# A change to a kernel

A Trainium2 kernel in Tile for eight cores. Each change is traced through the code before it is run; then its result is given, and at the end why.

## The inputs

From the reference program:

~~~python
kernel_name = 'mk_sandwich_d2_jaxref_r8_afba7b'
~~~

The reference program's inputs, by name, type and shape, before any split over the cores:

~~~text
L0_attn_embeddings: bfloat16 [16, 256, 128]
L0_attn_guidance_trajectories: bfloat16 [64, 128]
L0_ffn_gate_w: bfloat16 [8, 128]
L0_ffn_gate_b: bfloat16 [8]
L0_ffn_w1: bfloat16 [8, 512, 128]
L0_ffn_b1: bfloat16 [8, 512]
L0_ffn_w2: bfloat16 [8, 128, 512]
L0_ffn_b2: bfloat16 [8, 128]
L1_attn_w_q: bfloat16 [1024, 128]
L1_attn_w_kv: bfloat16 [128, 128]
L1_attn_w_out: bfloat16 [128, 1024]
L1_attn_ln_g: bfloat16 [128]
L1_attn_ln_b: bfloat16 [128]
L1_attn_lno_g: bfloat16 [128]
L1_attn_lno_b: bfloat16 [128]
L1_ffn_w1_w: bfloat16 [512, 128]
L1_ffn_w1_s: bfloat16 [512]
L1_ffn_w2_w: bfloat16 [512, 128]
L1_ffn_w2_s: bfloat16 [512]
L1_ffn_h1_w: bfloat16 [512, 512]
L1_ffn_h1_s: bfloat16 [512]
L1_ffn_h2_w: bfloat16 [512, 512]
L1_ffn_h2_s: bfloat16 [512]
L1_ffn_w3_w: bfloat16 [128, 512]
L1_ffn_w3_s: bfloat16 [128]
~~~

## The kernel

This version passes the check below. Parts that the changes do not touch are left out, as marked.

~~~python
import numpy as np
from concourse import mybir, bass
from concourse.replica_groups import CoreAddress, get_dma_mask_from_physical, logical_to_physical_core_id
F32 = mybir.dt.float32
BF = mybir.dt.bfloat16
U32 = mybir.dt.uint32
I32 = mybir.dt.int32
A = mybir.AluOpType
AF = mybir.ActivationFunctionType
AX = mybir.AxisListType.X
P = 128
EPS = 1e-5
LIMIT = 64.0 * 75.0 ** 2
def input_shard_spec():
    return {"L0_attn_embeddings": (("core_a", "core_b", "hbm"), None, None)}
def _band():
    S, W = 256, 8
    m = np.zeros((S, S), np.float32)
    for pos in range(1, S):
        w = min(pos, W)
        for k in range(W):
            idx = pos - W + k
            if idx < 0:
                continue
            j = k - (W - w)
            m[pos, idx] = np.float32(0.1) + np.float32(0.9) * np.float32(j) / np.float32(max(w - 1, 1)) if w > 1 else 0.1
    return m
def _consts():
    b = _band()
    return np.concatenate([b[0:P, 0:P].T, b[P:2 * P, 0:P].T, b[P:2 * P, P:2 * P].T], axis=1).astype(np.float32)
def _route(arm):
    base = arm.logical - arm.logical % 8
    root = logical_to_physical_core_id(base, arm.node_id_4)
    addr = CoreAddress.from_physical(root)
    masks = {r: get_dma_mask_from_physical(logical_to_physical_core_id(base + r, arm.node_id_4), root) for r in range(1, 8)}
    return addr.pnc, addr.rid, masks
def kernel(tc, ins, outs):
# ... lines 38 to 44 left out
    with ExitStack() as st:
        wp = st.enter_context(tc.sbuf_pool(name="wp", bufs=1))
        hpool = st.enter_context(tc.sbuf_pool(name="hpool", bufs=3))
        psh = [st.enter_context(tc.psum_pool(name=f"ps{h}", bufs=4)) for h in range(2)]
        def W(shape, name, dt=F32):
            return wp.tile(shape, dt, name=name)
        def PS(h, shape, name, dt=F32):
            return psh[h].tile(shape, dt, name=f"{name}_{h}", tag=f"one{h}")
# ... lines 53 to 66 left out
        epsb = W([P, 1], "epsb")
# ... lines 68 to 71 left out
        nc.vector.memset(ones_f[:], 1.0)
        def warm(n, h=0):
            wps = PS(h, [P, 512], "wps")
            for _ in range(n):
                tc.keep_in_program_order(nc.tensor.matmul(wps[:], lhsT=wrm[:, 0:P], rhs=wrm[:], start=True, stop=True))
# ... lines 77 to 85 left out
        idb = W([P, P], "idb", BF)
        nc.gpsimd.tensor_copy(out=idb[:], in_=IDt[:])
        ID = IDt[:]
# ... lines 89 to 98 left out
        def bcast(n, name):
            t = W([P, n], f"bc_{name}", BF)
            nc.gpsimd.dma_start(out=t[:], in_=ins[name][:].partition_broadcast(P))
            return t
        lnog, lnob = bcast(P, "L1_attn_lno_g"), bcast(P, "L1_attn_lno_b")
# ... lines 104 to 146 left out
        gt_ps = PS(0, [P, 64], "gt_ps")
        nc.tensor.transpose(out=gt_ps[:], in_=gh[:], identity=IDt[0:64, 0:64])
        ghT = W([P, 64], "ghT")
        nc.vector.tensor_copy(out=ghT[:], in_=gt_ps[:])
# ... lines 151 to 154 left out
        woC = W([P, 8, P], "woC", BF)
        fw1T = W([P, 512], "fw1T", BF)
        fw2T = W([P, 512], "fw2T", BF)
        fh1T = W([P, 4, 512], "fh1T", BF)
        fh2T = W([P, 4, 512], "fh2T", BF)
        fw3T = W([P, 4, P], "fw3T", BF)
        def gate_setup():
            gws = W([8, 1], "gws")
            nc.vector.reduce_sum(out=gws[:], in_=gw_b[:], axis=AX)
            gwc = W([8, P], "gwc")
            nc.vector.tensor_scalar(out=gws[:], in0=gws[:], scalar1=1.0 / P, scalar2=None, op0=A.mult)
            nc.vector.tensor_scalar(out=gwc[:], in0=gw_b[:], scalar1=gws[:, 0:1], scalar2=None, op0=A.subtract)
            gw_ps = PS(1, [P, 8], "gw_ps")
            nc.tensor.transpose(out=gw_ps[:], in_=gwc[:], identity=IDt[0:8, 0:8])
            nc.vector.tensor_copy(out=gwT[:], in_=gw_ps[:])
            mt_ps = PS(1, [P, 64], "mt_ps", BF)
            nc.tensor.transpose(out=mt_ps[:], in_=misc[:], identity=idb[0:64, 0:64])
            nc.vector.tensor_copy(out=mT[:], in_=mt_ps[:])
            nc.vector.memset(mcol[:, 0:1], 1.0 / P)
# ... lines 174 to 176 left out
        def mean_setup():
            mp = PS(0, [P, 12], "mp")
            for c in range(8):
                nc.tensor.matmul(mp[:, c:c + 1], lhsT=won[:, c * P:(c + 1) * P], rhs=mcol[:, 0:1], start=True, stop=True)
            for c in range(4):
                nc.tensor.matmul(mp[:, 8 + c:9 + c], lhsT=w3n[:, c * P:(c + 1) * P], rhs=mcol[:, 1:2], start=True, stop=True)
            nc.scalar.copy(out=wmean[:], in_=mp[:])
        def late_setup():
            for s in range(2):
                nc.gpsimd.tensor_copy(out=wkkT[:, 64 * s:64 * s + 64], in_=wkvT[:, 0, 0:64])
            nc.gpsimd.tensor_tensor(out=f3[:], in0=fw3R[:], in1=s3bc[:].unsqueeze(1).to_broadcast([P, 4, P]), op=A.mult)
            nc.gpsimd.tensor_tensor(out=fw1T[:], in0=fw1R[:, 0, :], in1=s1bc[:], op=A.mult)
            nc.gpsimd.tensor_tensor(out=fw2T[:], in0=fw2R[:, 0, :], in1=s2bc[:], op=A.mult)
            for wT, wR, sc in ((fh1T, fh1R, sh1bc), (fh2T, fh2R, sh2bc)):
                for c in range(4):
                    nc.gpsimd.tensor_tensor(out=wT[:, c, :], in0=wR[:, c, :], in1=sc[:], op=A.mult)
        def center_setup():
            nc.gpsimd.tensor_tensor(out=woC[:], in0=woT[:], in1=wmean[:, 0:8].unsqueeze(2).to_broadcast([P, 8, P]), op=A.subtract)
            nc.gpsimd.tensor_tensor(out=fw3T[:], in0=f3[:], in1=wmean[:, 8:12].unsqueeze(2).to_broadcast([P, 4, P]), op=A.subtract)
        nmax = W([1, 1], "nmax")
        kones = W([P, 1], "kones", BF)
        nc.vector.memset(kones[:], 1.0)
        def norm_setup():
            g2 = W([P, 2], "qg2")
            nc.gpsimd.tensor_tensor(out=g2[:], in0=mT[:, 32:34], in1=mT[:, 32:34], op=A.mult)
            g3 = W([P, 2], "qg3")
            nc.gpsimd.tensor_scalar(out=g3[:, 0:1], in0=g2[:, 0:1], scalar1=1.125, scalar2=None, op0=A.mult)
            nc.gpsimd.tensor_scalar(out=g3[:, 1:2], in0=g2[:, 1:2], scalar1=9.0, scalar2=None, op0=A.mult)
            wcol = W([P, 1], "wcol", BF)
            nc.gpsimd.tensor_tensor(out=wcol[:], in0=g3[:, 0:1], in1=g3[:, 1:2], op=A.add)
            sq = [wp.tile([P, 512], BF, name=f"wsq{k}", tag=f"TP0{k}01") for k in range(2)]
            for k in range(2):
                nc.gpsimd.tensor_tensor(out=sq[k][:], in0=wqT[:, 0, k * 512:(k + 1) * 512], in1=wqT[:, 0, k * 512:(k + 1) * 512], op=A.mult)
            G.update(wcol=wcol, wsq=sq)
        km = W([1, 2], "kmax")
        def query_mm():
            G["qn"] = qn = PS(1, [1, P], "qn")
            wcol, sq = G["wcol"], G["wsq"]
            for k in range(2):
                for j in range(8):
                    nc.tensor.matmul(qn[:, k * 64:(k + 1) * 64], lhsT=wcol[:], rhs=sq[k][:].rearrange("p (h j e) -> p j h e", h=8, j=8)[:, j], start=(j == 0), stop=(j == 7))
        def query_max():
            qh = W([1, 16], "qh")
            nc.vector.reduce_sum(out=qh[:], in_=G["qn"][:].rearrange("p (h e) -> p h e", e=8), axis=AX)
            nc.vector.reduce_max(out=nmax[:], in_=qh[:], axis=AX)
        def key_norm(h):
            kn = PS(0, [1, 256], f"kn{h}")
            nc.tensor.matmul(kn[:], lhsT=kones[:], rhs=H[h]["ks"][:], start=True, stop=True)
            nc.vector.reduce_max(out=km[:, h:h + 1], in_=kn[:], axis=AX)
        def check_norms():
            bd = W([1, 2], "bnd", I32)
            nc.gpsimd.tensor_scalar(out=bd[:], in0=km[:], scalar1=nmax[:, 0:1], scalar2=LIMIT, op0=A.mult, op1=A.is_le)
            safe = W([1, 1], "safe", I32)
            nc.gpsimd.tensor_tensor(out=safe[:], in0=bd[:, 0:1], in1=bd[:, 1:2], op=A.mult)
            return safe
        def exact_attention():
            with tc.For_i(0, 8, 1) as c:
                for h in range(2):
                    d = H[h]
                    kT, qT, v, aT = d["kT"], d["qT"], d["v"], d["aT"]
                    for t in range(2):
                        n = (t + 1) * P
                        qc = W([P, P], f"xq{t}{h}", BF)
                        nc.vector.tensor_copy(out=qc[:].unsqueeze(1), in_=qT[:, bass.ds(c, 1), t * P:(t + 1) * P])
                        sp = [PS(h, [P, 256], f"xsp{s}") for s in range(2)]
                        for s in range(2):
                            nc.tensor.matmul(sp[s][:, 0:n], lhsT=qc[64 * s:64 * s + 64, :], rhs=kT[64 * s:64 * s + 64, 0:n], start=True, stop=True)
                        sm = hpool.tile([P, 2, 256], F32, name="xsm", tag="hU")
                        for s in range(2):
                            nc.vector.tensor_copy(out=sm[:, s, 0:n], in_=sp[s][:, 0:n])
                        nc.gpsimd.affine_select(out=sm[:, :, t * P:n], in_=sm[:, :, t * P:n], pattern=[[0, 2], [-1, P]], compare_op=A.is_ge, fill=-3.0e38, base=0, channel_multiplier=1)
                        mx = W([P, 2], f"xmx{t}{h}")
                        nc.vector.reduce_max(out=mx[:], in_=sm[:, :, 0:n], axis=AX)
                        nb = W([P, 2], f"xnb{t}{h}")
                        nc.vector.tensor_scalar(out=nb[:], in0=mx[:], scalar1=-1.0 / 64, scalar2=None, op0=A.mult)
                        sum_ = W([P, 2], f"xsum{t}{h}")
                        E = wp.tile([P, 2, 256], BF, name=f"xE{t}{h}", tag=f"TP0{t}0{h}")
                        for s in range(2):
                            nc.scalar.activation(out=E[:, s, 0:n], in_=sm[:, s, 0:n], func=AF.Exp, scale=1.0 / 64, bias=nb[:, s:s + 1], accum_out=sum_[:, s:s + 1])
                        ep = PS(h, [P, 2, 2, P], "xep", BF)
                        for s in range(2):
                            for k in range(t + 1):
                                nc.tensor.transpose(out=ep[:, s, k, :], in_=E[:, s, k * P:(k + 1) * P], identity=idb[:])
                        eT = wp.tile([P, 2, 2, P], BF, name=f"xeT{t}{h}", tag=f"TP0{t}1{h}")
                        nc.vector.tensor_copy(out=eT[:, :, 0:t + 1, :], in_=ep[:, :, 0:t + 1, :])
                        av = PS(h, [P, 2, 64], "xav")
                        for s in range(2):
                            for k in range(t + 1):
                                nc.tensor.matmul(av[:, s, :], lhsT=eT[:, s, k, :], rhs=v[:, k, 0:64], start=(k == 0), stop=(k == t))
                        rc = W([P, 2], f"xrc{t}{h}")
                        nc.vector.reciprocal(out=rc[:], in_=sum_[:])
                        a = W([P, 2, 64], f"xa{t}{h}", BF)
                        nc.vector.tensor_tensor(out=a[:], in0=av[:], in1=rc[:].unsqueeze(2).to_broadcast([P, 2, 64]), op=A.mult)
                        ap = PS(h, [P, P], "xap", BF)
                        nc.tensor.transpose(out=ap[:], in_=a[:].rearrange("p s e -> p (s e)"), identity=idb[:])
                        nc.vector.tensor_copy(out=aT[:, bass.ds(c, 1), t * P:(t + 1) * P], in_=ap[:].unsqueeze(1))
        b1T = lambda e, c: mT[:, e * 4 + c:e * 4 + c + 1]
        lng, lnb = mT[:, 32:33], mT[:, 33:34]
        H = [dict() for _ in range(2)]
        G = dict()
        def stats(srcs, name):
            n = len(srcs)
            mv = W([P, n, 2], f"{name}_mv")
            for t, s in enumerate(srcs):
                bs = W([P, 6], f"{name}_bs{t}")
                nc.vector.bn_stats(out=bs[:], in_=s)
                nc.vector.bn_aggr(out=mv[:, t, :], in_=bs[:])
            return mv
        def rsqrt(src, name, n=2, scale=1.0, bias=None):
            tmp = W([P, n], f"{name}_l")
            dst = W([P, n], f"{name}_r")
            nc.scalar.activation(out=tmp[:], in_=src, func=AF.Ln, scale=scale, bias=(epsb if bias is None else bias)[:, 0:1])
            nc.scalar.activation(out=dst[:], in_=tmp[:], func=AF.Exp, scale=-0.5)
            return dst
        def rsqrt_pool(src, name, eng=nc.vector, n=2, scale=None, eps=EPS):
            tmp = W([P, n], f"{name}_l")
            dst = W([P, n], f"{name}_r")
            if scale is None:
                eng.tensor_scalar(out=tmp[:], in0=src, scalar1=eps, scalar2=None, op0=A.add)
            else:
                eng.tensor_scalar(out=tmp[:], in0=src, scalar1=scale, scalar2=eps, op0=A.mult, op1=A.add)
            nc.gpsimd.tensor_tensor(out=dst[:], in0=tmp[:], in1=mhalf[:, 0:n], op=A.pow)
            return dst
        def shift(mv, r, prev, name, n):
            t = W([P, n], f"{name}_t")
            nc.gpsimd.tensor_tensor(out=t[:], in0=mv, in1=r, op=A.mult)
            c = W([P, n], f"{name}_c")
            if prev is None:
                nc.gpsimd.tensor_scalar(out=c[:], in0=t[:], scalar1=-1.0, scalar2=None, op0=A.mult)
            else:
                nc.gpsimd.tensor_tensor(out=c[:], in0=prev, in1=t[:], op=A.subtract)
            return c
        R4 = range(4)
        def stageA():
            S = lambda shape, name, dt=F32: W(shape, f"A{name}", dt)
            mv = stats([x[:, t, :] for t in R4], "A1")
            r = rsqrt(mv[:, :, 1], "A1", 4)
            u = S([P, 4, P], "u")
            for t in R4:
                nc.vector.tensor_scalar(out=u[:, t, :], in0=x[:, t, :], scalar1=mv[:, t, 0:1], scalar2=r[:, t:t + 1], op0=A.subtract, op1=A.mult)
            dT = PS(1, [P, 4, P], "dT")
            df = PS(0, [P, 4, P], "df")
            for t in R4:
                last = t % 2 == 1
                nc.tensor.matmul(dT[:, t, :], lhsT=u[:, t, :], rhs=Dm[:], start=True, stop=last)
                if not last:
                    nc.tensor.matmul(dT[:, t, 127:128], lhsT=u[0:1, t + 1, :], rhs=Eb[:, 127:128], start=False, stop=True)
            for t in R4:
                last = t % 2 == 1
                nc.tensor.matmul(df[:, t, :], lhsT=Dm[:], rhs=u[:, t, :], start=True, stop=last)
                if not last:
                    nc.tensor.matmul(df[:, t, :], lhsT=Eb[:], rhs=u[0:1, t + 1, :], start=False, stop=True)
            dTs = S([P, 4, P], "dTs")
            nc.vector.tensor_copy(out=dTs[:, 0:2, :], in_=dT[:, 0:2, :])
            nc.scalar.copy(out=dTs[:, 2:4, :], in_=dT[:, 2:4, :])
            dots = PS(1, [P, 4, 64], "dots")
            for t in R4:
                nc.tensor.matmul(dots[:, t, :], lhsT=dTs[:, t, :], rhs=ghT[:], start=True, stop=True)
            warm(8, 1)
            m2 = S([P, 4], "m2")
            for t in R4:
                sq = S([P, P], f"sq{t}")
                nc.scalar.activation(out=sq[:], in_=df[:, t, :], func=AF.Square, accum_out=m2[:, t:t + 1])
            m2c = S([P, 4], "m2c")
            nc.vector.tensor_scalar(out=m2c[:], in0=m2[:], scalar1=1e-18, scalar2=None, op0=A.max)
            val = S([P, 4], "val")
            nc.vector.tensor_scalar(out=val[:], in0=m2[:], scalar1=1e-12, scalar2=None, op0=A.is_gt)
            lm = S([P, 4], "lm")
            nc.scalar.activation(out=lm[:], in_=m2c[:], func=AF.Ln)
            rn = S([P, 4], "rn")
            nc.scalar.activation(out=rn[:], in_=lm[:], func=AF.Exp, scale=-0.5)
            mx = S([P, 4], "mx")
            nc.vector.reduce_max(out=mx[:], in_=dots[:], axis=AX)
# ... lines 350 to 355 left out
            E = S([P, 4, 64], "E")
            se = S([P, 4], "se")
            for t in R4:
                nc.scalar.activation(out=E[:, t, :], in_=dots[:, t, :], func=AF.Exp, scale=sc[:, t:t + 1], bias=nb[:, t:t + 1])
            mag = S([P, 4], "mag")
            nc.scalar.activation(out=mag[:], in_=lm[:], func=AF.Exp, scale=0.5)
            e4 = S([P, 4], "e4")
            nc.scalar.activation(out=e4[:], in_=mag[:], func=AF.Exp, scale=-4.0)
            eT = PS(1, [64, 4, P], "eT")
            for t in R4:
                nc.tensor.transpose(out=eT[:, t, :], in_=E[:, t, :], identity=ID)
            warm(2)
            den = S([P, 4], "den")
# ... lines 369 to 373 left out
            R = S([P, 4, P + 1], "R")
# ... lines 375 to 419 left out
        def gate():
            S = lambda shape, name, dt=F32: W(shape, f"G{name}", dt)
# ... lines 422 to 484 left out
        def moe():
            S = lambda shape, name, dt=F32: W(shape, f"M{name}", dt)
            oh, xwT, ohb = G["oh"], G["xwT"], G["ohb"]
            acc = S([P, 4, P], "acc")
            def up(e):
                ht = hpool.tile([P, 4, 512], BF, name="hT")
                for c in R4:
                    hps = PS(c % 2, [P, 512], "hps")
                    o = (e % 2) * 512 + c * P
                    nc.tensor.matmul(hps[:], lhsT=w1T[e // 2][:, 0, o:o + P], rhs=xwT[:], start=True, stop=True)
                    if c < 3 or e % 2 == 1:
                        nc.scalar.activation(out=ht[:, c, :], in_=hps[:], func=AF.Relu, bias=b1T(e, c))
                    else:
                        nc.vector.tensor_scalar(out=ht[:, c, :], in0=hps[:], scalar1=b1T(e, c), scalar2=0.0, op0=A.add, op1=A.max)
                return ht
            def down(e, ht):
                for h in range(2):
                    yps = PS(h, [P, 2, P], "yps")
                    for k in range(2):
                        t = 2 * h + k
                        for c in R4:
                            nc.tensor.matmul(yps[:, k, :], lhsT=ht[:, c, t * P:(t + 1) * P], rhs=w2T[e // 2][:, c, (e % 2) * P:(e % 2 + 1) * P], start=(c == 0), stop=(c == 3))
                    for k in range(2):
                        t = 2 * h + k
                        nc.vector.scalar_tensor_tensor(out=acc[:, t, :], in0=yps[:, k, :], scalar=oh[:, t, e:e + 1], in1=acc[:, t, :], op0=A.mult, op1=A.add)
# ... lines 510 to 519 left out
            def up2(e, h):
                ht = hpool.tile([P, 4, 256], BF, name="hU")
# ... lines 522 to 533 left out
            def down2(e, h, ht):
                yps = PS(h, [P, 2, P], "yps")
                for k in range(2):
                    for c in R4:
                        nc.tensor.matmul(yps[:, k, :], lhsT=ht[:, c, k * P:(k + 1) * P], rhs=w2T[e // 2][:, c, (e % 2) * P:(e % 2 + 1) * P], start=(c == 0), stop=(c == 3))
                for k in range(2):
                    t = 2 * h + k
                    nc.vector.scalar_tensor_tensor(out=acc[:, t, :], in0=yps[:, k, :], scalar=oh[:, t, e:e + 1], in1=acc[:, t, :], op0=A.mult, op1=A.add)
            NJ = 5
# ... lines 543 to 551 left out
            def ln2_stats(h):
                mv = stats([acc[:, 2 * h + t, :] for t in range(2)], f"M2{h}")
                r = (rsqrt_pool if h else rsqrt)(mv[:, :, 1], f"M2{h}")
                H[h]["m2"] = (mv, r)
            def ln2_apply(h):
                mv, r = H[h]["m2"]
                for t in range(2):
                    nc.vector.scalar_tensor_tensor(out=x2[:, 2 * h + t, :], in0=acc[:, 2 * h + t, :], scalar=r[:, t:t + 1], in1=G["x1"][:, 2 * h + t, :], op0=A.mult, op1=A.add)
                c = shift(mv[:, :, 0], r[:], G["c"][h][:], f"M2{h}", 2)
                H[h].update(x=x2[:, 2 * h:2 * h + 2, :], c=c)
# ... lines 562 to 574 left out
        def ln3_stats(h):
            x2 = H[h]["x"]
            mv = stats([x2[:, t, :] for t in range(2)], f"T1{h}")
            if h:
                rr = rsqrt_pool(mv[:, :, 1], f"T1{h}", nc.gpsimd, scale=1.0 + EPS, eps=EPS * EPS)
            else:
                rr = rsqrt(mv[:, :, 1], f"T1{h}", scale=1.0 + EPS, bias=eps2b)
            H[h]["m3"] = (mv, rr)
        def TT(h):
            return lambda shape, name, dt=F32: W(shape, f"T{name}{h}", dt)
        def ln3_norm(h):
            d, S = H[h], TT(h)
            mv, rr = d["m3"]
            xn = S([P, 2, P], "xn", BF)
            for t in range(2):
                nc.vector.tensor_scalar(out=xn[:, t, :], in0=d["x"][:, t, :], scalar1=mv[:, t, 0:1], scalar2=rr[:, t:t + 1], op0=A.subtract, op1=A.mult)
            d["xn"] = xn
        def ln3_tr(h):
            d, S = H[h], TT(h)
            xn = d["xn"]
            xp = PS(1, [P, 2 * P], f"xp3{h}", BF)
            for t in range(2):
                nc.tensor.transpose(out=xp[:, t * P:(t + 1) * P], in_=xn[:, t, :], identity=idb[:])
            xT = S([P, 2 * P], "xT", BF)
            nc.vector.tensor_scalar(out=xT[:], in0=xp[:], scalar1=lng, scalar2=lnb, op0=A.mult, op1=A.add)
            d["xT"] = xT
        def k_proj(h):
            d, S = H[h], TT(h)
            kp = PS(1, [P, 2 * P], f"kp{h}")
            nc.tensor.matmul(kp[:], lhsT=wkkT[:], rhs=d["xT"][:], start=True, stop=True)
# ... lines 605 to 612 left out
            d["P0"] = [[wp.tile([P, 2, 256], BF, name=f"TP0{g}{s}{h}", tag=f"TP0{g}{s}{h}") for s in range(2)] for g in range(4)]
# ... lines 614 to 617 left out
        def q_mm(h, g):
            d = H[h]
            qp = PS(0 if h and g > 1 else 1, [P, 2, 256], f"qp{h}")
            for k in range(2):
                c = 2 * g + k
                nc.tensor.matmul(qp[:, k, :], lhsT=wqT[:, 0, c * P:(c + 1) * P], rhs=d["xT"][:], start=True, stop=True)
            d["qp"][g] = qp
        def q_cp(h, g):
            d = H[h]
            nc.vector.tensor_copy(out=d["qT"][:, 2 * g:2 * g + 2, :], in_=d["qp"][g][:])
        def v_mm(h):
            d = H[h]
            d["vp"] = PS(1 - h, [P, 2, 64], f"vp{h}")
            for t in range(2):
                nc.tensor.matmul(d["vp"][:, t, :], lhsT=d["xT"][:, t * P:(t + 1) * P], rhs=wkvT[:, 0, 64:128], start=True, stop=True)
        def v_cp(h):
            d = H[h]
            v = TT(h)([P, 2, 65], "v", BF)
            nc.gpsimd.memset(v[:, :, 64:65], 1.0)
            nc.vector.tensor_copy(out=v[:, :, 0:64], in_=d["vp"][:])
            d["v"] = v
        def s_mm(h, g):
            d = H[h]
            kT, qT = d["kT"], d["qT"]
            sps = [PS(h, [P, 2, 256], f"sp{s}") for s in range(2)]
            for k in range(2):
                for s in range(2):
                    nc.tensor.matmul(sps[s][:, k, :], lhsT=kT[64 * s:64 * s + 64, 0:P], rhs=qT[64 * s:64 * s + 64, 2 * g + k, :], start=True, stop=True)
            for s in range(2):
                p = d["P0"][g][s]
                nc.scalar.activation(out=p[:], in_=sps[s][:], func=AF.Exp, scale=1.0 / 64)
                nc.gpsimd.affine_select(out=p[:, :, 0:P], in_=p[:, :, 0:P], pattern=[[0, 2], [1, P]], compare_op=A.is_ge, fill=0.0, base=0, channel_multiplier=-1)
        def s_mm1(h, gg):
            d = H[h]
            kT, qT = d["kT"], d["qT"]
            sps = [PS(h, [P, 4, P], f"sq{s}") for s in range(2)]
            for k in range(4):
                for s in range(2):
                    nc.tensor.matmul(sps[s][:, k, :], lhsT=kT[64 * s:64 * s + 64, P:2 * P], rhs=qT[64 * s:64 * s + 64, 4 * gg + k, P:2 * P], start=True, stop=True)
            for s in range(2):
                p = d["P1"][gg][s]
                nc.scalar.activation(out=p[:], in_=sps[s][:], func=AF.Exp, scale=1.0 / 64)
                nc.gpsimd.affine_select(out=p[:], in_=p[:], pattern=[[0, 4], [1, P]], compare_op=A.is_ge, fill=0.0, base=0, channel_multiplier=-1)
        CH = ((0, 6), (6, 6), (12, 4))
        def av_mm(h, t, j):
            d = H[h]
            lo, n = CH[j]
            v, P0, P1 = d["v"], d["P0"], d["P1"]
            av = PS(h, [P, n, 65], "av")
            for i in range(n):
                c, s = (lo + i) // 2, (lo + i) % 2
                nc.tensor.matmul(av[:, i, :], lhsT=P0[c // 2][s][:, c % 2, t * P:(t + 1) * P], rhs=v[:, 0, :], start=True, stop=(t == 0))
                if t == 1:
                    nc.tensor.matmul(av[:, i, :], lhsT=P1[c // 4][s][:, c % 4, :], rhs=v[:, 1, :], start=False, stop=True)
            d["av"][t, j] = av
        def av_nm(h, t, j):
            d = H[h]
            lo, n = CH[j]
            av, rc, a = d["av"][t, j], d["rc"][t], d["a"][t]
            nc.vector.reciprocal(out=rc[:, lo:lo + n], in_=av[:, :, 64])
            nc.vector.tensor_tensor(out=a[:, lo:lo + n, :], in0=av[:, :, 0:64], in1=rc[:, lo:lo + n].unsqueeze(2).to_broadcast([P, n, 64]), op=A.mult)
        def a_tr(h, t):
            d = H[h]
            a, aT = d["a"][t], d["aT"]
            split = h == 1 and t == 1
            aps = PS(h, [P, 4 if split else 8, P], "aps", BF)
            apt = PS(h, [P, 4, P], "apt", BF) if split else aps[:, 4:8, :]
            for c in range(8):
                nc.tensor.transpose(out=aps[:, c, :] if c < 4 else apt[:, c - 4, :], in_=a[:, 2 * c:2 * c + 2, :], identity=idb[:])
            if h == 0 and t == 0:
                nc.vector.tensor_copy(out=aT[:, :, 0:P], in_=aps[:])
            elif not split:
                nc.scalar.copy(out=aT[:, :, t * P:(t + 1) * P], in_=aps[:])
            else:
                nc.scalar.copy(out=aT[:, 0:4, P:2 * P], in_=aps[:, 0:4, :])
                nc.vector.tensor_copy(out=aT[:, 4:8, P:2 * P], in_=apt[:])
        def fill(n, h):
            wps = PS(h, [P, 512], "wps")
            for _ in range(n):
                nc.tensor.matmul(wps[:], lhsT=wrm[:, 0:P], rhs=wrm[:], start=True, stop=True)
        def attention():
            ln3_tr(0)
            fill(1, 0)
            k_proj(0)
            G["ln2_stats"](1)
# ... lines 703 to 705 left out
            G["ln2_apply"](1)
            fill(1, 0)
            s_mm(0, 0)
            q_cp(0, 1)
# ... lines 710 to 716 left out
            q_mm(0, 3)
            s_mm1(0, 0)
            q_cp(0, 3)
            query_max()
# ... lines 721 to 726 left out
            q_cp(1, 0)
            s_mm1(0, 1)
            q_mm(1, 1)
            q_cp(1, 1)
# ... lines 731 to 737 left out
            v_cp(1)
            av_mm(0, 0, 0)
            av_nm(0, 0, 0)
            s_mm1(1, 0)
            for j in (1, 2):
                av_mm(0, 0, j)
                av_nm(0, 0, j)
            s_mm(1, 2)
            key_norm(0)
            key_norm(1)
            s_mm(1, 3)
            a_tr(0, 0)
            for j in range(3):
                av_mm(0, 1, j)
                av_nm(0, 1, j)
            s_mm1(1, 1)
            G["safe"] = check_norms()
            a_tr(0, 1)
            for j in range(3):
                av_mm(1, 0, j)
                av_nm(1, 0, j)
            av_mm(1, 1, 0)
            out_proj(0)
            av_mm(1, 1, 1)
            a_tr(1, 0)
            av_mm(1, 1, 2)
            for j in range(3):
                av_nm(1, 1, j)
            a_tr(1, 1)
            out_scale(0)
        def out_proj(h, again=""):
            d = H[h]
            S = lambda shape, name, dt=F32: W(shape, f"T{name}{h}{again}", dt)
            aT = d["aT"]
            opj = PS(h, [P, 2, P], "opj")
            for t in range(2):
                for c in range(8):
                    nc.tensor.matmul(opj[:, t, :], lhsT=aT[:, c, t * P:(t + 1) * P], rhs=woC[:, c, :], start=(c == 0), stop=(c == 7))
            ss = S([P, 2], "ss")
            if not again:
                d["jk"] = [S([P, P], f"jk{t}", BF) for t in range(2)]
                d["z2"] = S([P, 2, P], "z2")
            for t in range(2):
                nc.scalar.activation(out=d["jk"][t][:], in_=opj[:, t, :], func=AF.Square, accum_out=ss[:, t:t + 1])
            d["r2"] = rsqrt(ss[:], f"T2{h}{again}", scale=1.0 / P)
            d["opj"] = opj
        def out_scale(h):
            d = H[h]
            opj, r = d["opj"], d["r2"]
            for t in range(2):
                nc.vector.scalar_tensor_tensor(out=d["z2"][:, t, :], in0=opj[:, t, :], scalar=r[:, t:t + 1], in1=lnog[:], op0=A.mult, op1=A.mult)
        def attn_tail(h):
            d = H[h]
            S = lambda shape, name, dt=F32: W(shape, f"T{name}{h}", dt)
            x2 = d["x"]
            z2 = d["z2"]
            z3 = S([P, 2, P], "z3")
            nc.vector.tensor_tensor(out=z3[:], in0=z2[:], in1=lnob[:].unsqueeze(1).to_broadcast([P, 2, P]), op=A.add)
            mv = stats([z3[:, t, :] for t in range(2)], f"T3{h}")
            r = (rsqrt_pool if h else rsqrt)(mv[:, :, 1], f"T3{h}")
            x3 = S([P, 2, P], "x3")
            for t in range(2):
                nc.vector.scalar_tensor_tensor(out=x3[:, t, :], in0=z3[:, t, :], scalar=r[:, t:t + 1], in1=x2[:, t, :], op0=A.mult, op1=A.add)
            mv2 = stats([x3[:, t, :] for t in range(2)], f"F1{h}")
            r2 = (rsqrt_pool if h else rsqrt)(mv2[:, :, 1], f"F1{h}")
            if h == 0:
                pin = S([P, 2], "pin")
                tc.keep_in_program_order(nc.scalar.activation(out=pin[:], in_=H[1]["r2"][:], func=AF.Gelu))
            if h == 1:
                warm(12)
            xn = S([P, 2, P], "xn4", BF)
            for t in range(2):
                nc.vector.tensor_scalar(out=xn[:, t, :], in0=x3[:, t, :], scalar1=mv2[:, t, 0:1], scalar2=r2[:, t:t + 1], op0=A.subtract, op1=A.mult)
            c = shift(mv[:, :, 0], r[:], d["c"][:], f"T3{h}", 2)
            x3s = S([P, 2, P], "x3s")
            nc.gpsimd.tensor_tensor(out=x3s[:], in0=x3[:], in1=c[:].unsqueeze(2).to_broadcast([P, 2, P]), op=A.add)
            d.update(x=x3s, xn4=xn)
        def ffn_a(h):
            d = H[h]
            S = lambda shape, name, dt=F32: W(shape, f"F{name}{h}", dt)
            xn = d["xn4"]
            xp = PS(h, [P, 2 * P], "xp4", BF)
            for t in range(2):
                nc.tensor.transpose(out=xp[:, t * P:(t + 1) * P], in_=xn[:, t, :], identity=idb[:])
            xT = S([P, 2 * P], "xT", BF)
            if h:
                tc.keep_in_program_order(nc.scalar.copy(out=xT[:], in_=xp[:]))
            else:
                nc.vector.tensor_copy(out=xT[:], in_=xp[:])
            h0 = S([P, 4, 256], "h0", BF)
            for b in range(2):
                pa = PS(h, [P, 2, 256], "ffa")
                pb = PS(h, [P, 2, 256], "ffb")
                th = wp.tile([P, 2, 256], BF, name=f"Fth{b}{h}", tag=f"TP00{b}{h}")
                ga = wp.tile([P, 2, 256], BF, name=f"Fga{b}{h}", tag=f"TP01{b}{h}")
                gb = wp.tile([P, 2, 256], BF, name=f"Fgb{b}{h}", tag=f"TP02{b}{h}")
                for k in range(2):
                    c = 2 * b + k
                    nc.tensor.matmul(pa[:, k, :], lhsT=fw1T[:, c * P:(c + 1) * P], rhs=xT[:], start=True, stop=True)
                for k in range(2):
                    c = 2 * b + k
                    nc.tensor.matmul(pb[:, k, :], lhsT=fw2T[:, c * P:(c + 1) * P], rhs=xT[:], start=True, stop=True)
                if b == 1:
                    if h == 0:
                        warm(6, 1)
                tanh = nc.scalar.activation(out=th[:], in_=pa[:], func=AF.Tanh, scale=0.5)
                if h == 0:
                    tc.keep_in_program_order(tanh)
                half = nc.scalar.activation(out=gb[:], in_=pb[:], func=AF.Copy, scale=0.5)
                if h == 0:
                    tc.keep_in_program_order(half)
                nc.vector.scalar_tensor_tensor(out=ga[:], in0=th[:], scalar=1.0, in1=pa[:], op0=A.add, op1=A.mult)
                nc.vector.tensor_tensor(out=h0[:, 2 * b:2 * b + 2, :], in0=ga[:], in1=gb[:], op=A.mult)
            d["h0"] = h0
        def ffn_h(h, src, wT, nm):
            d = H[h]
            S = lambda shape, name, dt=F32: W(shape, f"F{name}{h}", dt)
            cur = d[src]
            nx = S([P, 4, 256], nm, BF)
            for b in range(2):
                hps = PS(h, [P, 2, 256], "ff" + nm)
                for k in range(2):
                    o = 2 * b + k
                    for c in range(4):
                        nc.tensor.matmul(hps[:, k, :], lhsT=wT[:, c, o * P:(o + 1) * P], rhs=cur[:, c, :], start=(c == 0), stop=(c == 3))
                nc.scalar.activation(out=nx[:, 2 * b:2 * b + 2, :], in_=hps[:], func=AF.Gelu)
            d[nm] = nx
        def ffn_c(h):
            d = H[h]
            S = lambda shape, name, dt=F32: W(shape, f"F{name}{h}", dt)
            cur = d["h2"]
            yp = PS(h, [P, 2, P], "ffy")
            for t in range(2):
                for c in range(4):
                    nc.tensor.matmul(yp[:, t, :], lhsT=cur[:, c, t * P:(t + 1) * P], rhs=fw3T[:, c, :], start=(c == 0), stop=(c == 3))
            ss = S([P, 2], "ss")
            for t in range(2):
                junk = S([P, P], f"jk{t}", BF)
                nc.scalar.activation(out=junk[:], in_=yp[:, t, :], func=AF.Square, scale=P ** -0.5, accum_out=ss[:, t:t + 1])
            r = rsqrt_pool(ss[:], f"F2{h}", nc.gpsimd)
            xo = W([P, 2, P], f"xo{h}", BF)
            for t in range(2):
                nc.vector.scalar_tensor_tensor(out=xo[:, t, :], in0=yp[:, t, :], scalar=r[:, t:t + 1], in1=d["x"][:, t, :], op0=A.mult, op1=A.add)
            d["xo"] = xo
        ev = [W([P, 8, 2 * P], f"ev{h}", BF) for h in range(2)]
        for h in range(2):
            nc.gpsimd.memset(ev[h][:], 0.0)
        def send(h, cc):
            recv = cc.sems[h]
            xo = H[h]["xo"]
            xof = xo[:].rearrange("p t d -> p (t d)")
            for arm in tc.SwitchCoreId([mybir.EngineType.Pool], n=128):
                pid, rid, masks = _route(arm)
                r = arm.logical % 8
                if r:
                    cc.remote_dma(ev[h][:, r, :], xof, remote_sem=recv, pid=pid, routing_id=rid, dma_engine_mask=masks[r])
                else:
                    if h == 0:
                        cc.wait_entry_barrier(synchronizes=[])
                    cc.wait_inc(recv, sum(m.bit_count() for m in masks.values()), acquire=[ev[h][:]])
        def store(h):
            xo = H[h]["xo"]
            o4 = out.rearrange("(r h) (t p) d -> h p r t d", h=2, p=P)
            nc.scalar.dma_start(out=o4[h, :, 0, :, :], in_=xo[:])
            for t in range(2):
                nc.sync.dma_start(out=o4[h, :, 1:8, t, :], in_=ev[h][:, 1:8, t * P:(t + 1) * P])
        stageA()
        gate_setup()
        gate()
        late_setup()
        moe()
        with tc.manual_schedule(engines={mybir.EngineType.PE, mybir.EngineType.DVE, mybir.EngineType.Activation, mybir.EngineType.Pool}):
            attention()
        ok = nc.values_load(G["safe"][:], min_val=0, max_val=1)
        with tc.If(ok == 0):
            exact_attention()
            out_proj(0, "x")
            out_scale(0)
        out_proj(1)
        out_scale(1)
        attn_tail(0)
        attn_tail(1)
        with tc.collective(replica_groups=[list(range(8))], shared_outs=[ev[0][:], ev[1][:]], sems=2) as cc:
            ffn_a(0)
            ffn_a(1)
            ffn_h(0, "h0", fh1T, "h1")
            ffn_h(0, "h1", fh2T, "h2")
            ffn_h(1, "h0", fh1T, "h1")
            ffn_c(0)
            send(0, cc)
            ffn_h(1, "h1", fh2T, "h2")
            ffn_c(1)
            send(1, cc)
        store(0)
        store(1)
~~~

## The check

Each version is built for the chip and then run in the instruction-level simulator with its race detector on. The run must end, and the outputs must be finite and agree with the reference within bounds. A version can fail by a data race, a semaphore race, a deadlock, NaN or inf, wrong values, a read of memory that it has not written, or a refusal by the build. The simulator fills memory that was never written with NaN and refuses most reads of bytes that still belong to an earlier tile. Tile gives a tile its slot at its first write; tiles of one tag take their slots in the order in which the code first writes them, while other ready work may be reordered; a deadlock over slots is found when the kernel is built.

## Change 1, to the kernel above

~~~diff
--- before.py
+++ after.py
@@ -238,7 +238,7 @@
                         n = (t + 1) * P
                         qc = W([P, P], f"xq{t}{h}", BF)
                         nc.vector.tensor_copy(out=qc[:].unsqueeze(1), in_=qT[:, bass.ds(c, 1), t * P:(t + 1) * P])
-                        sp = [PS(h, [P, 256], f"xsp{s}") for s in range(2)]
+                        sp = [PS(1, [P, 256], f"xsp{s}") for s in range(2)]
                         for s in range(2):
                             nc.tensor.matmul(sp[s][:, 0:n], lhsT=qc[64 * s:64 * s + 64, :], rhs=kT[64 * s:64 * s + 64, 0:n], start=True, stop=True)
                         sm = hpool.tile([P, 2, 256], F32, name="xsm", tag="hU")
@@ -253,13 +253,13 @@
                         E = wp.tile([P, 2, 256], BF, name=f"xE{t}{h}", tag=f"TP0{t}0{h}")
                         for s in range(2):
                             nc.scalar.activation(out=E[:, s, 0:n], in_=sm[:, s, 0:n], func=AF.Exp, scale=1.0 / 64, bias=nb[:, s:s + 1], accum_out=sum_[:, s:s + 1])
-                        ep = PS(h, [P, 2, 2, P], "xep", BF)
+                        ep = PS(1, [P, 2, 2, P], "xep", BF)
                         for s in range(2):
                             for k in range(t + 1):
                                 nc.tensor.transpose(out=ep[:, s, k, :], in_=E[:, s, k * P:(k + 1) * P], identity=idb[:])
                         eT = wp.tile([P, 2, 2, P], BF, name=f"xeT{t}{h}", tag=f"TP0{t}1{h}")
                         nc.vector.tensor_copy(out=eT[:, :, 0:t + 1, :], in_=ep[:, :, 0:t + 1, :])
-                        av = PS(h, [P, 2, 64], "xav")
+                        av = PS(1, [P, 2, 64], "xav")
                         for s in range(2):
                             for k in range(t + 1):
                                 nc.tensor.matmul(av[:, s, :], lhsT=eT[:, s, k, :], rhs=v[:, k, 0:64], start=(k == 0), stop=(k == t))
@@ -267,7 +267,7 @@
                         nc.vector.reciprocal(out=rc[:], in_=sum_[:])
                         a = W([P, 2, 64], f"xa{t}{h}", BF)
                         nc.vector.tensor_tensor(out=a[:], in0=av[:], in1=rc[:].unsqueeze(2).to_broadcast([P, 2, 64]), op=A.mult)
-                        ap = PS(h, [P, P], "xap", BF)
+                        ap = PS(1, [P, P], "xap", BF)
                         nc.tensor.transpose(out=ap[:], in_=a[:].rearrange("p s e -> p (s e)"), identity=idb[:])
                         nc.vector.tensor_copy(out=aT[:, bass.ds(c, 1), t * P:(t + 1) * P], in_=ap[:].unsqueeze(1))
         b1T = lambda e, c: mT[:, e * 4 + c:e * 4 + c + 1]
@@ -747,15 +747,18 @@
             key_norm(1)
             s_mm(1, 3)
             a_tr(0, 0)
+            s_mm1(1, 1)
             for j in range(3):
                 av_mm(0, 1, j)
                 av_nm(0, 1, j)
-            s_mm1(1, 1)
             G["safe"] = check_norms()
+            av_mm(1, 0, 0)
+            av_nm(1, 0, 0)
+            av_mm(1, 0, 1)
             a_tr(0, 1)
-            for j in range(3):
-                av_mm(1, 0, j)
-                av_nm(1, 0, j)
+            av_nm(1, 0, 1)
+            av_mm(1, 0, 2)
+            av_nm(1, 0, 2)
             av_mm(1, 1, 0)
             out_proj(0)
             av_mm(1, 1, 1)
@@ -764,112 +767,109 @@
             for j in range(3):
                 av_nm(1, 1, j)
             a_tr(1, 1)
-            out_scale(0)
-        def out_proj(h, again=""):
-            d = H[h]
-            S = lambda shape, name, dt=F32: W(shape, f"T{name}{h}{again}", dt)
+            fill(3, 0)
+        def out_proj(h, again=False):
+            d, S = H[h], TT(h)
             aT = d["aT"]
-            opj = PS(h, [P, 2, P], "opj")
+            if not again:
+                d["opj"] = PS(h, [P, 2, P], "opj")
+                d["ss"] = S([P, 2], "ss")
+                d["jk"] = [S([P, P], f"jk{t}", BF) for t in range(2)]
+                d["z2"] = S([P, 2, P], "z2")
+                d["lt"] = S([P, 2], "lt")
+                d["r2"] = S([P, 2], "r2")
+            opj, ss = d["opj"], d["ss"]
             for t in range(2):
                 for c in range(8):
                     nc.tensor.matmul(opj[:, t, :], lhsT=aT[:, c, t * P:(t + 1) * P], rhs=woC[:, c, :], start=(c == 0), stop=(c == 7))
-            ss = S([P, 2], "ss")
-            if not again:
-                d["jk"] = [S([P, P], f"jk{t}", BF) for t in range(2)]
-                d["z2"] = S([P, 2, P], "z2")
             for t in range(2):
                 nc.scalar.activation(out=d["jk"][t][:], in_=opj[:, t, :], func=AF.Square, accum_out=ss[:, t:t + 1])
-            d["r2"] = rsqrt(ss[:], f"T2{h}{again}", scale=1.0 / P)
-            d["opj"] = opj
+            nc.scalar.activation(out=d["lt"][:], in_=ss[:], func=AF.Ln, scale=1.0 / P, bias=epsb[:, 0:1])
+            nc.scalar.activation(out=d["r2"][:], in_=d["lt"][:], func=AF.Exp, scale=-0.5)
         def out_scale(h):
             d = H[h]
-            opj, r = d["opj"], d["r2"]
-            for t in range(2):
-                nc.vector.scalar_tensor_tensor(out=d["z2"][:, t, :], in0=opj[:, t, :], scalar=r[:, t:t + 1], in1=lnog[:], op0=A.mult, op1=A.mult)
-        def attn_tail(h):
-            d = H[h]
-            S = lambda shape, name, dt=F32: W(shape, f"T{name}{h}", dt)
-            x2 = d["x"]
-            z2 = d["z2"]
-            z3 = S([P, 2, P], "z3")
-            nc.vector.tensor_tensor(out=z3[:], in0=z2[:], in1=lnob[:].unsqueeze(1).to_broadcast([P, 2, P]), op=A.add)
-            mv = stats([z3[:, t, :] for t in range(2)], f"T3{h}")
-            r = (rsqrt_pool if h else rsqrt)(mv[:, :, 1], f"T3{h}")
-            x3 = S([P, 2, P], "x3")
-            for t in range(2):
-                nc.vector.scalar_tensor_tensor(out=x3[:, t, :], in0=z3[:, t, :], scalar=r[:, t:t + 1], in1=x2[:, t, :], op0=A.mult, op1=A.add)
-            mv2 = stats([x3[:, t, :] for t in range(2)], f"F1{h}")
-            r2 = (rsqrt_pool if h else rsqrt)(mv2[:, :, 1], f"F1{h}")
-            if h == 0:
-                pin = S([P, 2], "pin")
-                tc.keep_in_program_order(nc.scalar.activation(out=pin[:], in_=H[1]["r2"][:], func=AF.Gelu))
-            if h == 1:
-                warm(12)
-            xn = S([P, 2, P], "xn4", BF)
-            for t in range(2):
-                nc.vector.tensor_scalar(out=xn[:, t, :], in0=x3[:, t, :], scalar1=mv2[:, t, 0:1], scalar2=r2[:, t:t + 1], op0=A.subtract, op1=A.mult)
+            for t in range(2):
+                nc.vector.scalar_tensor_tensor(out=d["z2"][:, t, :], in0=d["opj"][:, t, :], scalar=d["r2"][:, t:t + 1], in1=lnog[:], op0=A.mult, op1=A.mult)
+        def out_bias(h):
+            d = H[h]
+            d["z3"] = TT(h)([P, 2, P], "z3")
+            nc.vector.tensor_tensor(out=d["z3"][:], in0=d["z2"][:], in1=lnob[:].unsqueeze(1).to_broadcast([P, 2, P]), op=A.add)
+        def ln4_stats(h):
+            d = H[h]
+            mv = stats([d["z3"][:, t, :] for t in range(2)], f"T3{h}")
+            d["m4"] = (mv, (rsqrt_pool if h else rsqrt)(mv[:, :, 1], f"T3{h}"))
+        def ln4_apply(h):
+            d = H[h]
+            d["x3"] = TT(h)([P, 2, P], "x3")
+            r = d["m4"][1]
+            for t in range(2):
+                nc.vector.scalar_tensor_tensor(out=d["x3"][:, t, :], in0=d["z3"][:, t, :], scalar=r[:, t:t + 1], in1=d["x"][:, t, :], op0=A.mult, op1=A.add)
+        def ln5_stats(h):
+            d = H[h]
+            mv = stats([d["x3"][:, t, :] for t in range(2)], f"F1{h}")
+            d["m5"] = (mv, (rsqrt_pool if h else rsqrt)(mv[:, :, 1], f"F1{h}"))
+        def ln5_apply(h):
+            d = H[h]
+            mv, r = d["m5"]
+            d["xn4"] = TT(h)([P, 2, P], "xn4", BF)
+            for t in range(2):
+                nc.vector.tensor_scalar(out=d["xn4"][:, t, :], in0=d["x3"][:, t, :], scalar1=mv[:, t, 0:1], scalar2=r[:, t:t + 1], op0=A.subtract, op1=A.mult)
+        def ln4_shift(h):
+            d, S = H[h], TT(h)
+            mv, r = d["m4"]
             c = shift(mv[:, :, 0], r[:], d["c"][:], f"T3{h}", 2)
-            x3s = S([P, 2, P], "x3s")
-            nc.gpsimd.tensor_tensor(out=x3s[:], in0=x3[:], in1=c[:].unsqueeze(2).to_broadcast([P, 2, P]), op=A.add)
-            d.update(x=x3s, xn4=xn)
-        def ffn_a(h):
-            d = H[h]
-            S = lambda shape, name, dt=F32: W(shape, f"F{name}{h}", dt)
-            xn = d["xn4"]
+            d["xr"] = S([P, 2, P], "x3s")
+            nc.gpsimd.tensor_tensor(out=d["xr"][:], in0=d["x3"][:], in1=c[:].unsqueeze(2).to_broadcast([P, 2, P]), op=A.add)
+        def FF(h):
+            return lambda shape, name, dt=F32: W(shape, f"F{name}{h}", dt)
+        def ffn_tr(h):
+            d, S = H[h], FF(h)
             xp = PS(h, [P, 2 * P], "xp4", BF)
             for t in range(2):
-                nc.tensor.transpose(out=xp[:, t * P:(t + 1) * P], in_=xn[:, t, :], identity=idb[:])
-            xT = S([P, 2 * P], "xT", BF)
-            if h:
-                tc.keep_in_program_order(nc.scalar.copy(out=xT[:], in_=xp[:]))
-            else:
-                nc.vector.tensor_copy(out=xT[:], in_=xp[:])
-            h0 = S([P, 4, 256], "h0", BF)
-            for b in range(2):
-                pa = PS(h, [P, 2, 256], "ffa")
-                pb = PS(h, [P, 2, 256], "ffb")
-                th = wp.tile([P, 2, 256], BF, name=f"Fth{b}{h}", tag=f"TP00{b}{h}")
-                ga = wp.tile([P, 2, 256], BF, name=f"Fga{b}{h}", tag=f"TP01{b}{h}")
-                gb = wp.tile([P, 2, 256], BF, name=f"Fgb{b}{h}", tag=f"TP02{b}{h}")
+                nc.tensor.transpose(out=xp[:, t * P:(t + 1) * P], in_=d["xn4"][:, t, :], identity=idb[:])
+            d["fT"] = S([P, 2 * P], "xT", BF)
+            nc.scalar.copy(out=d["fT"][:], in_=xp[:])
+            d["h0"] = S([P, 4, 256], "h0", BF)
+            d["g"] = dict()
+        def ffn_up(h, b):
+            d = H[h]
+            pa = PS(h, [P, 2, 256], "ffa")
+            pb = PS(h, [P, 2, 256], "ffb")
+            for wT, ps in ((fw1T, pa), (fw2T, pb)):
                 for k in range(2):
                     c = 2 * b + k
-                    nc.tensor.matmul(pa[:, k, :], lhsT=fw1T[:, c * P:(c + 1) * P], rhs=xT[:], start=True, stop=True)
-                for k in range(2):
-                    c = 2 * b + k
-                    nc.tensor.matmul(pb[:, k, :], lhsT=fw2T[:, c * P:(c + 1) * P], rhs=xT[:], start=True, stop=True)
-                if b == 1:
-                    if h == 0:
-                        warm(6, 1)
-                tanh = nc.scalar.activation(out=th[:], in_=pa[:], func=AF.Tanh, scale=0.5)
-                if h == 0:
-                    tc.keep_in_program_order(tanh)
-                half = nc.scalar.activation(out=gb[:], in_=pb[:], func=AF.Copy, scale=0.5)
-                if h == 0:
-                    tc.keep_in_program_order(half)
-                nc.vector.scalar_tensor_tensor(out=ga[:], in0=th[:], scalar=1.0, in1=pa[:], op0=A.add, op1=A.mult)
-                nc.vector.tensor_tensor(out=h0[:, 2 * b:2 * b + 2, :], in0=ga[:], in1=gb[:], op=A.mult)
-            d["h0"] = h0
-        def ffn_h(h, src, wT, nm):
-            d = H[h]
-            S = lambda shape, name, dt=F32: W(shape, f"F{name}{h}", dt)
+                    nc.tensor.matmul(ps[:, k, :], lhsT=wT[:, c * P:(c + 1) * P], rhs=d["fT"][:], start=True, stop=True)
+            th = wp.tile([P, 2, 256], BF, name=f"Fth{b}{h}", tag=f"TP00{b}{h}")
+            gb = wp.tile([P, 2, 256], BF, name=f"Fgb{b}{h}", tag=f"TP02{b}{h}")
+            nc.scalar.activation(out=th[:], in_=pa[:], func=AF.Tanh, scale=0.5)
+            nc.scalar.activation(out=gb[:], in_=pb[:], func=AF.Copy, scale=0.5)
+            d["g"][b] = (pa, th, gb)
+        def ffn_glu(h, b):
+            d = H[h]
+            pa, th, gb = d["g"][b]
+            ga = wp.tile([P, 2, 256], BF, name=f"Fga{b}{h}", tag=f"TP01{b}{h}")
+            nc.vector.scalar_tensor_tensor(out=ga[:], in0=th[:], scalar=1.0, in1=pa[:], op0=A.add, op1=A.mult)
+            nc.vector.tensor_tensor(out=d["h0"][:, 2 * b:2 * b + 2, :], in0=ga[:], in1=gb[:], op=A.mult)
+        def ffn_h(h, src, wT, nm, b):
+            d = H[h]
             cur = d[src]
-            nx = S([P, 4, 256], nm, BF)
-            for b in range(2):
-                hps = PS(h, [P, 2, 256], "ff" + nm)
-                for k in range(2):
-                    o = 2 * b + k
-                    for c in range(4):
-                        nc.tensor.matmul(hps[:, k, :], lhsT=wT[:, c, o * P:(o + 1) * P], rhs=cur[:, c, :], start=(c == 0), stop=(c == 3))
-                nc.scalar.activation(out=nx[:, 2 * b:2 * b + 2, :], in_=hps[:], func=AF.Gelu)
-            d[nm] = nx
-        def ffn_c(h):
-            d = H[h]
-            S = lambda shape, name, dt=F32: W(shape, f"F{name}{h}", dt)
-            cur = d["h2"]
-            yp = PS(h, [P, 2, P], "ffy")
-            for t in range(2):
+            if b == 0:
+                d[nm] = FF(h)([P, 4, 256], nm, BF)
+            hps = PS(h, [P, 2, 256], "ff" + nm)
+            for k in range(2):
+                o = 2 * b + k
                 for c in range(4):
-                    nc.tensor.matmul(yp[:, t, :], lhsT=cur[:, c, t * P:(t + 1) * P], rhs=fw3T[:, c, :], start=(c == 0), stop=(c == 3))
+                    nc.tensor.matmul(hps[:, k, :], lhsT=wT[:, c, o * P:(o + 1) * P], rhs=cur[:, c, :], start=(c == 0), stop=(c == 3))
+            nc.scalar.activation(out=d[nm][:, 2 * b:2 * b + 2, :], in_=hps[:], func=AF.Gelu)
+        def ffn_y(h):
+            d = H[h]
+            d["yp"] = PS(h, [P, 2, P], "ffy")
+            for t in range(2):
+                for c in range(4):
+                    nc.tensor.matmul(d["yp"][:, t, :], lhsT=d["h2"][:, c, t * P:(t + 1) * P], rhs=fw3T[:, c, :], start=(c == 0), stop=(c == 3))
+        def ffn_out(h):
+            d, S = H[h], FF(h)
+            yp = d["yp"]
             ss = S([P, 2], "ss")
             for t in range(2):
                 junk = S([P, P], f"jk{t}", BF)
@@ -877,7 +877,7 @@
             r = rsqrt_pool(ss[:], f"F2{h}", nc.gpsimd)
             xo = W([P, 2, P], f"xo{h}", BF)
             for t in range(2):
-                nc.vector.scalar_tensor_tensor(out=xo[:, t, :], in0=yp[:, t, :], scalar=r[:, t:t + 1], in1=d["x"][:, t, :], op0=A.mult, op1=A.add)
+                nc.vector.scalar_tensor_tensor(out=xo[:, t, :], in0=yp[:, t, :], scalar=r[:, t:t + 1], in1=d["xr"][:, t, :], op0=A.mult, op1=A.add)
             d["xo"] = xo
         ev = [W([P, 8, 2 * P], f"ev{h}", BF) for h in range(2)]
         for h in range(2):
@@ -911,22 +911,54 @@
         ok = nc.values_load(G["safe"][:], min_val=0, max_val=1)
         with tc.If(ok == 0):
             exact_attention()
-            out_proj(0, "x")
+            out_proj(0, True)
+        M3 = {mybir.EngineType.PE, mybir.EngineType.DVE, mybir.EngineType.Activation}
+        with tc.manual_schedule(engines=M3 | {mybir.EngineType.Pool}):
             out_scale(0)
-        out_proj(1)
-        out_scale(1)
-        attn_tail(0)
-        attn_tail(1)
+            out_proj(1)
+            fill(4, 0)
+            out_bias(0)
+            ln4_stats(0)
+            out_scale(1)
+            ln4_apply(0)
+            out_bias(1)
+            ln4_stats(1)
+            ln5_stats(0)
+            ln4_shift(0)
+            pin = W([P, 2], "pin")
+            nc.scalar.activation(out=pin[:], in_=H[0]["m5"][1][:], func=AF.Gelu)
+            ln4_apply(1)
+            ln5_apply(0)
+            ffn_tr(0)
+            fill(2, 0)
+            ln5_stats(1)
+            ln4_shift(1)
+            ffn_up(0, 0)
+            ffn_up(0, 1)
+            ln5_apply(1)
+            ffn_tr(1)
         with tc.collective(replica_groups=[list(range(8))], shared_outs=[ev[0][:], ev[1][:]], sems=2) as cc:
-            ffn_a(0)
-            ffn_a(1)
-            ffn_h(0, "h0", fh1T, "h1")
-            ffn_h(0, "h1", fh2T, "h2")
-            ffn_h(1, "h0", fh1T, "h1")
-            ffn_c(0)
+            with tc.manual_schedule(engines=M3):
+                ffn_glu(0, 0)
+                ffn_up(1, 0)
+                ffn_glu(0, 1)
+                ffn_up(1, 1)
+                for b in range(2):
+                    ffn_h(0, "h0", fh1T, "h1", b)
+                for b in range(2):
+                    ffn_glu(1, b)
+                for b in range(2):
+                    ffn_h(1, "h0", fh1T, "h1", b)
+                for b in range(2):
+                    ffn_h(0, "h1", fh2T, "h2", b)
+                ffn_h(1, "h1", fh2T, "h2", 0)
+                ffn_y(0)
+                ffn_h(1, "h1", fh2T, "h2", 1)
+                ffn_out(0)
             send(0, cc)
-            ffn_h(1, "h1", fh2T, "h2")
-            ffn_c(1)
+            with tc.manual_schedule(engines=M3):
+                ffn_y(1)
+                ffn_out(1)
             send(1, cc)
         store(0)
         store(1)
~~~

### Trace

1. Hunks in order.
 - `exact_attention`: `sp`, `ep`, `av`, `ap` go from tag `one{h}` to `one1`.
 - `attention`: `s_mm1(1, 1)` moves ahead of the `av_mm(0, 1, j)` loop; `a_tr(0, 1)` now falls between `av_mm(1, 0, 1)` and `av_nm(1, 0, 1)`; `out_scale(0)` leaves, `fill(3, 0)` enters.
 - `out_proj`: the second call rewrites `d["opj"]`, `ss`, `jk`, `lt`, `r2` instead of making new tiles.
 - `attn_tail`, `ffn_a`, `ffn_c` are split into small functions; the residual gets key `xr`, the transposed input `fT`.
 - Driver: a four-engine manual block follows the `If`; two three-engine manual blocks sit in the collective.

2. Does `exact_attention` fit in `one1`? Four slots, one bank each: `sp[0]` and `sp[1]` are [P,256] fp32, 1 KiB; `ep` is 2·2·128 bf16, 1 KiB; `av` is 512 B; `ap` is 256 B. Each (h, t) body first writes sp0, sp1, ep, av, ap. By `ep`, both `sp` have been copied by `nc.vector.tensor_copy(out=sm...)`. `av` needs `eT`, which has read `ep`; `ap` needs `a`, which has read `av`. At most two tiles are needed live together, so trips c = 0, 3 and 7, with both halves, never need a fifth slot. Entering the `If`, the last `one1` tiles are `aps` and `apt` of `a_tr(1, 1)`, both read by the copies in it.

3. Is `opj` of half 0 safe across the `If`? Its first write is `out_proj(0)` in `attention`, and its last read is `out_scale(0)` in the new block. It keeps one `one0` slot meanwhile. Inside the `If` no other tile uses `one0`, and `fill(3, 0)` takes one of the other three, with no reader to wait for. The held slot blocks nothing.

4. Does the second `out_proj` give right numbers when taken? It reads `aT`, rewritten by the last copy in `exact_attention`. The matmuls have `start=(c == 0)`, and the t = 0 group closes before t = 1 starts. The PSUM page of the Trainium skill says `first_mm` clears the bits over the whole bank but leaves data, so the finished t = 0 sums survive. The rewrite comes after the earlier `Square` reads of the same tile, which Tile's access tracking orders. Then `ss`, `lt`, `r2` are rewritten. `accum_out` already went to fresh tiles in the passing code, so it replaces rather than adds.

5. When the `If` is not taken, does `out_scale(0)` read something unwritten? `opj` and `r2` were written by the unconditional `out_proj(0)`, and `z2` is created there and written only now. The old `d["r2"] = rsqrt(...)` in the branch could rebind the Python name; the new code binds once under `if not again`, so both paths name the same bytes.

6. Slots in `attention`. `s_mm1(1, 1)` needs `qT` of heads 4 to 7 in the second half; its old place was also after `s_mm(1, 3)`, which already uses group 3. Group 2 is used by `s_mm(1, 2)`. Its two `sq` tiles are in `one1`, freed by the `Exp` that follows. The `P1` tags are in a left-out part of `k_proj`. Then `av(1,0,0)` is written and read; `av(1,0,1)` waits over `a_tr(0, 1)`, whose `aps` is in `one0`. In `one1` one tile is live there.

7. The tail of `attention`: `av(1,1,0)`, `av(1,1,1)`, `aps` of `a_tr(1, 0)`, `av(1,1,2)` reach four in `one1`. `a_tr(1, 0)` needs `a` from `av_nm(1, 0, 2)`, now before it. The next two tiles, `aps` and `apt`, need two releases: the ACT copy of `a_tr(1, 0)` and `av_nm(1, 1, 0)`, both earlier on their engines. `out_proj(0)` needs `aT` from `a_tr(0, 1)`, also earlier. No cycle.

8. Do the half-1 value products find their inputs? `av_mm(1, 0, 0)` reads `P0` groups 0 to 2; `av_mm(1, 0, 2)` reads group 3, written in `s_mm(1, 3)`. `av_mm(1, 1, j)` reads both `P1` groups, written by `s_mm1(1, 0)` and `s_mm1(1, 1)`. `a` and `rc` are made in left-out lines.

9. Does the new block after the `If` run out of `one0`? Order: `opj` (freed by `out_scale(0)`), `wps`, `xp4`, `wps`, `ffa`/`ffb` for b = 0, `ffa`/`ffb` for b = 1. Both `ffa` stay live until `ffn_glu` in the collective; each `ffb` goes after its `Copy`, `xp4` after the ACT copy in `ffn_tr(0)`. The worst point is `ffb` of b = 1: two `ffa` plus `ffb` make three. `one1` holds `opj` of half 1 until `out_scale(1)`, then `xp4` of half 1. Four slots suffice.

10. In the collective: `ffn_up(1, 0)` and `(1, 1)` put two `ffa` in `one1`, freed by `ffn_glu(1, b)` ahead of `ffn_h(1, ...)`. `one0` is emptied by `ffn_glu(0, 0)` and `(0, 1)` before `ffn_h(0, ...)`. `yp` of half 0 stays over only `ffn_h(1, "h1", fh2T, "h2", 1)`, whose tile is in `one1`.

11. Could fixed queues cross? Every value is produced at an earlier program point than its use: `out_bias(0)` after `out_scale(0)`, `ln4_stats(1)` after `out_bias(1)`, `ln5_apply(0)` after `ln5_stats(0)`, `ffn_tr(1)` after `ln5_apply(1)`. With slot needs met in the same order, queues following it cannot wait on one another in a ring.

12. Names and reuse. `ln4_apply` reads `d["x"]`, still x2, and `ffn_out` reads `d["xr"]`, from `ln4_shift(0)` and `(1)`. `Tr20`, `Tlt0` are two-column tiles, distinct from the printed names. `th`, `ga`, `gb` reuse tags `TP00`, `TP01`, `TP02` with [P,2,256] bf16, 1 KiB each; the last `P0` readers are the `av_mm(1, 1, j)`, and `E`/`eT` finish in the `If`. `ga` is first written later than `gb`, but under another tag.

13. Operands: `scalar_tensor_tensor` in `ffn_glu` has `pa` alone in PSUM; `out_scale` has only `opj`; no GpSimd instruction touches PSUM. `pin` reads a written `m5` statistic. All legal.

14. Sends: Pool is left out of `M3`, so the waits in `send(0, cc)` precede Pool's `rsqrt_pool` for half 1 on the root. The other cores' half-0 sends need nothing from the root's half 1. `recv` is still one semaphore per half, with unchanged counts. Moving `ffn_up(0, b)` ahead of the collective touches no `ev` bytes.

15. Forecast: no printed line yields a fault. The riskiest access is `opj` held across the `If` and rewritten inside; it is closed by the move of every branch tile to `one1` and by `if not again`. Remaining doubt lies in left-out tags and in how the builder takes manual blocks inside the collective.

Verdict before the run: it passes the check (chance of passing: 79 in 100).

### Result

The version passed the check.

## Why change 1 passed

A near version deadlocked:

~~~text
concourse.bass_interp.DeadlockException: Deadlock detected!
Tile xsp0_0_1491 (needed by I-1477, BassTileLoopBlock from kernel.py::233) is waiting for a slot of tag 'one0' of pool 'ps0' (bufs=4); only 1 of that tag's slots is held (by opj_0_1380), but this control-flow block can't start until as many are free as its body uses.
If the tiles on a line above must be live at the same time, raise bufs= for their tag or give some of them another tag.
Core 0 deadlocked waiting for tile slot xsp0_0_1491 (space=PSUM, bytes=262144, tag=Some("one0_ps0_101")) in instruction I-1477
[cut]
~~~

From that version to this one:

~~~diff
--- before.py
+++ after.py
@@ -239,5 +239,5 @@
                         qc = W([P, P], f"xq{t}{h}", BF)
                         nc.vector.tensor_copy(out=qc[:].unsqueeze(1), in_=qT[:, bass.ds(c, 1), t * P:(t + 1) * P])
-                        sp = [PS(h, [P, 256], f"xsp{s}") for s in range(2)]
+                        sp = [PS(1, [P, 256], f"xsp{s}") for s in range(2)]
                         for s in range(2):
                             nc.tensor.matmul(sp[s][:, 0:n], lhsT=qc[64 * s:64 * s + 64, :], rhs=kT[64 * s:64 * s + 64, 0:n], start=True, stop=True)
@@ -254,5 +254,5 @@
                         for s in range(2):
                             nc.scalar.activation(out=E[:, s, 0:n], in_=sm[:, s, 0:n], func=AF.Exp, scale=1.0 / 64, bias=nb[:, s:s + 1], accum_out=sum_[:, s:s + 1])
-                        ep = PS(h, [P, 2, 2, P], "xep", BF)
+                        ep = PS(1, [P, 2, 2, P], "xep", BF)
                         for s in range(2):
                             for k in range(t + 1):
@@ -260,5 +260,5 @@
                         eT = wp.tile([P, 2, 2, P], BF, name=f"xeT{t}{h}", tag=f"TP0{t}1{h}")
                         nc.vector.tensor_copy(out=eT[:, :, 0:t + 1, :], in_=ep[:, :, 0:t + 1, :])
-                        av = PS(h, [P, 2, 64], "xav")
+                        av = PS(1, [P, 2, 64], "xav")
                         for s in range(2):
                             for k in range(t + 1):
@@ -268,5 +268,5 @@
                         a = W([P, 2, 64], f"xa{t}{h}", BF)
                         nc.vector.tensor_tensor(out=a[:], in0=av[:], in1=rc[:].unsqueeze(2).to_broadcast([P, 2, 64]), op=A.mult)
-                        ap = PS(h, [P, P], "xap", BF)
+                        ap = PS(1, [P, P], "xap", BF)
                         nc.tensor.transpose(out=ap[:], in_=a[:].rearrange("p s e -> p (s e)"), identity=idb[:])
                         nc.vector.tensor_copy(out=aT[:, bass.ds(c, 1), t * P:(t + 1) * P], in_=ap[:].unsqueeze(1))
~~~

The change holds `d["opj"]` of half 0, a `one0` slot, across the `If`: `out_proj(0)` writes it in `attention`, and `out_scale(0)` reads it only after the branch. The message gives the rule that decides the case: a control-flow block "can't start until as many are free as its body uses". In the near version `sp`, `ep`, `av` and `ap` used `PS(h, ...)`, so the half-0 part of every trip wanted `one0`. The pool has `bufs=4`; one slot was held by `opj_0_1380`, whose last reader comes after the block and depends on it, so it could not be freed first. The message names `xsp0_0_1491` as the tile that waits.

With `PS(1, ...)` in all four places the body uses no `one0` slot. Entry then depends on `one1`, whose last tiles, `aps` and `apt` of `a_tr(1, 1)`, are released by that function's copies. `opj` of half 1 is first written after the `If`, so nothing holds `one1` across the branch. `out_proj(0, True)` takes no PSUM tile, because `d["opj"]` is made only under `if not again`.

The kernel before change 1 had `PS(h, ...)` too. There `out_scale(0)` ended `attention` and released the first `opj`, and the branch made its own `opj` and ran its own `out_scale(0)`.

On a chip. No chip run of this version is shown, and a pass in the simulator leaves that open.

The trace in hindsight. The forecast was right. Step 3 decided it ("Inside the `If` no other tile uses `one0`"), with step 2 on `one1` at entry; neither states the rule on free slots at block entry, and step 2's count of tiles live at once would have passed the near version too, which deadlocked.

Step 1: "instead of making new tiles" is false of `jk`, which the old `out_proj` too made only under `if not again`.

Step 6: "needs `qT` of heads 4 to 7" is false: `4 * gg + k` gives pair indices 4 to 7, which are heads 8 to 15.

Step 8: "`av_mm(1, 0, 0)` reads `P0` groups 0 to 2" is false: `c` is 0 to 2, so `c // 2` gives groups 0 and 1.

Step 14: "the waits in `send(0, cc)` precede Pool's `rsqrt_pool`" is false of `cc.wait_inc`, which by default holds no engine; later accesses to `ev` wait.

Steps 6 and 8 leave `P1`, `a` and `rc` to unprinted lines. The pass settles the doubt about manual blocks inside the collective.

When a change keeps a PSUM tile live across an `If` or loop, count the slots of its tag that the block's body uses against those free at entry, not the tiles live at once inside; a tile whose last reader depends on the block cannot release its slot first.
